# A change to a kernel

A Trainium2 kernel in raw Bass. Each change is traced through the code before it is run; then its result is given, and at the end why.

## The inputs

From the reference program:

~~~python
kernel_name = 'mk_audio_tower_d1_tok_audfeat2048_r4_b63ad5'
~~~

The reference program's inputs, by name, type and shape:

~~~text
x: float32 [128, 375, 64]
L0_tok_W: float32 [1024, 512]
L0_tok_b: float32 [512]
L0_tok_g1: float32 [1024]
L0_tok_b1: float32 [1024]
L0_tok_g2: float32 [512]
L0_tok_b2: float32 [512]
L0_attn_Wq: float32 [512, 16, 128]
L0_attn_Wk: float32 [512, 4, 128]
L0_attn_Wv: float32 [512, 4, 128]
L0_attn_Wo: float32 [2048, 512]
L0_ffn_gate_w: float32 [512, 8]
L0_ffn_w1: float32 [8, 512, 448]
L0_ffn_w2: float32 [8, 448, 512]
L0_ffn_w3: float32 [8, 512, 448]
L0_ffn_sw1: float32 [512, 448]
L0_ffn_sw2: float32 [448, 512]
L0_ffn_sw3: float32 [512, 448]
L0_ffn_expert_bias: float32 [8]
~~~

## The kernel

This version passes the check below. Parts that the changes do not touch are left out, as marked.

~~~python
from contextlib import ExitStack
import numpy as np
import concourse.bass as bass
from concourse import mybir
ALU = mybir.AluOpType
ACT = mybir.ActivationFunctionType
AX = mybir.AxisListType
F32 = mybir.dt.float32
F32R = mybir.dt.float32r
U32 = mybir.dt.uint32
P = 128
BATCH, FRAMES, FEAT, TIN = 128, 375, 64, 16
NPATCH = FRAMES // TIN
IN_DIM = TIN * FEAT
DIM = 512
TOK = BATCH * NPATCH
WSEQ = 16
WT = WSEQ * NPATCH
WIN = TOK // WT
ROWS = [128, 128, WT - 256]
TPW = len(ROWS)
KC = DIM // P
XC = IN_DIM // P
EPS_TOK = 1e-6
EPS_LN = 1e-5
def pieces(j):
    out, n, end = [], 128 * j, 128 * j + ROWS[j]
# ... lines 28 to 36 left out
def rows_of(i):
    return ROWS[i % TPW]
# ... lines 39 to 59 left out
def tokenise(nc, x, W, b, g1, b1, g2, b2, ident, h_sb, normed_t):
    with ExitStack() as ctx:
        def sb(name, shape, dt=F32):
            return ctx.enter_context(nc.sbuf_tensor(name, shape, dt))
        def sem(name):
            return ctx.enter_context(nc.semaphore(name))
# ... lines 66 to 90 left out
        xt_ps = ctx.enter_context(nc.psum_tensor("xt_ps", [P, 4, KC, P], F32))
        acc = ctx.enter_context(nc.psum_tensor("acc", [P, 2, DIM], F32))
        ht_ps = ctx.enter_context(nc.psum_tensor("ht_ps", [P, 2, KC, P], F32))
# ... lines 94 to 104 left out
        var_ready = [sem(f"var_ready{i}") for i in range(3)]
# ... lines 106 to 151 left out
        def _(pool):
# ... lines 153 to 159 left out
            for c in range(XC):
                pool.tensor_scalar(b1_wide[:, c, :], zeros[:], b1_col[:, c:c + 1], None, ALU.add)\
                    .then_inc(b1_spread, 1)
            def power(n, at):
                i, R, N = at[1] % 3, rows_of(at[1]), number(at)
                col = slice(i, i + 1)
                pool.wait_ge(mv_done[n], N + 1)
                pool.tensor_tensor(ve[n][0:R, col], mv[n][0:R, i, 1:2], eps[0:R, n:n + 1], ALU.add)\
                    .then_inc(var_ready[n], 1)
# ... lines 169 to 171 left out
                pool.wait_ge(var_ready[n], N + 1)
# ... lines 173 to 180 left out
            def store(at):
                (u, i), j = at, at[1] % TPW
                pool.wait_ge(ht_lo_done, number(at) + 1)
                pool.dma_start(normed_t[u * 2 + i // TPW, :, :, :, 128 * j:128 * j + ROWS[j]],
                             ht[:, i % 3, :, :, 0:ROWS[j]].bitcast(F32)).then_inc(ht_stored[i % 3], 16)
# ... lines 186 to 193 left out
        def _(act):
# ... lines 195 to 205 left out
            def patches_high(at):
# ... lines 207 to 209 left out
                for half in range(2):
                    act.wait_ge(xt_done, 2 * number(at) + half + 1)
                    act.copy(xt_hi[:, i % 2, half * KC:half * KC + KC, 0:R],
                             xt_ps[:, 2 * (i % 2) + half, :, 0:R]).then_inc(xt_hi_done, 1)
            def h_high(at):
# ... lines 215 to 218 left out
                act.copy(ht[:, i % 3, 0, :, 0:R], ht_ps[:, i % 2, :, 0:R]).then_inc(ht_hi_done, 1)
# ... lines 220 to 236 left out
        def _(pe):
            pe.wait_ge(b1_spread, XC)
            for c in range(XC):
                pe.wait_ge(w_in[c], 16)
                mm = pe.matmul(acc[:, 0, :], b1_wide[:, c, :], w_raw[:, c, :], start=c == 0, stop=c == XC - 1)
            mm.then_inc(bias_mm, 1)
            def patches_t(at):
                i, R = at[1], rows_of(at[1])
                pe.wait_ge(xhat_ready, number(at) + 1)
                for half in range(2):
                    if not first(at, 2):
                        pe.wait_ge(xt_lo_done, 2 * (number(at) - 2) + half + 1)
                    for c in range(KC):
                        k = half * KC + c
                        mm = pe.transpose(xt_ps[:, 2 * (i % 2) + half, c, 0:R],
                                          xin[0:R, i % 3, k * P:k * P + P], ident[0:R, 0:R])
                    mm.then_inc(xt_done, 1)
            def project(at):
# ... lines 255 to 260 left out
                for c in range(XC):
                    if first(at, 1):
                        pe.wait_ge(w_ready, c + 1)
                    for lhs, rhs in ((xt_hi, w_hi), (xt_lo, w_hi), (xt_hi, w_lo)):
                        mm = pe.matmul(acc[0:R, i % 2, :], lhs[:, i % 2, c, 0:R], rhs[:, c, :],
                                       start=c == 0 and lhs is xt_hi and rhs is w_hi,
                                       stop=c == XC - 1 and rhs is w_lo)
                mm.then_inc(acc_done, 1)
            def h_t(at):
# ... lines 270 to 273 left out
                for c in range(KC):
                    mm = pe.transpose(ht_ps[:, i % 2, c, 0:R], norm3[0:R, i % 2, c * P:c * P + P],
                                      ident[0:R, 0:R])
                mm.then_inc(ht_done, 1)
# ... lines 278 to 286 left out
        def _(dve):
            def weights_low():
# ... lines 289 to 293 left out
                dve.tensor_tensor(bias_row[:], acc[:, 0, :], bias_row[:], ALU.add).then_inc(bias_ready, 1)
# ... lines 295 to 306 left out
            def step(u, i):
# ... lines 308 to 311 left out
                if at := back(u, i, XHAT + 1):
                    k, R = at[1] % 2, rows_of(at[1])
                    for half in range(2):
                        dve.wait_ge(xt_hi_done, 2 * number(at) + half + 1)
                        chunks = slice(half * KC, half * KC + KC)
# ... lines 317 to 320 left out
                if at := projected:
                    k, R = at[1] % 2, rows_of(at[1])
                    dve.wait_ge(acc_done, number(at) + 1)
                    dve.tensor_tensor(proj[0:R, k, :], acc[0:R, k, :], bias_row[0:R, :], ALU.add)\
# ... lines 325 to 340 left out
                if at := to_h:
                    k, s, R = at[1] % 2, at[1] % 3, rows_of(at[1])
                    dve.wait_ge(centred, number(at) + 1)
                    dve.scalar_tensor_tensor(h_sb[0:R, number(at), :], proj[0:R, k, :], rstd[1][0:R, s:s + 1],
                                             b2_row[0:R, :], ALU.mult, ALU.add).then_inc(h_ready, 1)
# ... lines 346 to 355 left out
HEADS, KV_HEADS, HD = 16, 4, 128
REP = HEADS // KV_HEADS
GSEQ = 4
GT = GSEQ * NPATCH
GPW = WSEQ // GSEQ
QW = REP * HD
WCOLS = QW + 2 * HD + DIM
WPART = WCOLS // 2
EPS_QK = 1e-6
MASKED = -16384.0
BF16 = mybir.dt.bfloat16
TURNS = KV_HEADS * WIN // 2
TURNS_HEAD = WIN // 2
def attend(nc, Wq, Wk, Wv, Wo, ident, h_sb, normed_t):
    with ExitStack() as ctx:
        def sb(name, shape, dt=F32):
            return ctx.enter_context(nc.sbuf_tensor(name, shape, dt))
        def sem(name):
            return ctx.enter_context(nc.semaphore(name))
        w_raw = sb("aw_raw", [P, WPART])
        w_hi = sb("aw_hi", [P, 2, KC, WCOLS], F32R)
        w_lo = sb("aw_lo", [P, 2, KC, WCOLS], F32R)
        hn = sb("hn", [P, 2, 2, KC, WT], F32R)
        scratch = sb("scratch", [P, 2 * WPART])
        squares = scratch[:, 0:QW]
        rden = scratch[:, QW:QW + REP * GT]
        o_norm = scratch[:, QW + REP * GT:QW + 2 * REP * GT]
        normed = sb("normed", [P, 2, QW])
        ssq = sb("ssq", [P, 4, REP])
        var = sb("var", [P, 4, REP])
        rs = sb("rs", [P, 4, REP])
        minus_half = sb("aminus_half", [P, REP])
        q_t = sb("q_t", [P, 2, REP, WT], F32R)
        k_t = sb("k_t", [P, 2, WT], F32R)
        v = sb("v", [GT, 2, GPW, HD], F32R)
        e = sb("e", [GT, 2, REP * GT])
        p_hi = sb("p_hi", [GT, 2, REP * GT], F32R)
        p_lo = sb("p_lo", [GT, 2, REP * GT], F32R)
# ... lines 394 to 401 stand in the diff
        o_ps = ctx.enter_context(nc.psum_tensor("o_ps", [P, DIM], F32))
        den_ps = ctx.enter_context(nc.psum_tensor("den_ps", [P, DIM], F32))
        consts = sem("aconsts")
        mask_steps = sem("mask_steps")
        first_in = [sem(f"afirst_in{c}") for c in range(4)]
        w_in = sem("aw_in")
        w_hi_done = sem("aw_hi_done")
        w_lo_done = sem("aw_lo_done")
# ... lines 410 to 416 stand in the diff
        turned = sem("turned")
        turned_hi = sem("turned_hi")
        turned_lo = sem("turned_lo")
        v_hi_done = sem("v_hi_done")
        v_lo_done = sem("v_lo_done")
        scores_done = sem("scores_done")
        exp_done = sem("exp_done")
        p_hi_done = sem("p_hi_done")
        p_lo_done = sem("p_lo_done")
# ... lines 426 to 433 stand in the diff
        out_done = sem("out_done")
        h_added = sem("h_added")
        first_raw = [w_raw[:], normed[:].rearrange("p a n -> p (a n)")[:, 0:WPART], scratch[:, 0:WPART],
                     scratch[:, WPART:2 * WPART]]
        RAWS = len(first_raw)
        FIRST_PARTS = [(c, half) for half in range(2) for c in range(KC)]
        K = 1
        TILE_AT = [0, None, 1, 2]
        def count(at):
            return at[0] * 2 + at[1]
        def first_step(at, n=1):
            return isinstance(at[0], int) and count(at) < n
        def steps(eng, step):
            def both(u, i):
                step(earlier(u, i, 0, TURNS, 2), earlier(u, i, 1, TURNS, 2))
            run_steps(eng, TURNS, 2, 1, both)
        def slot(at):
            return at[0] // TURNS_HEAD % 2
        def part_source(head, c, half):
            rows = bass.ds(c * P, P)
            if half == 0:
                return [(0, Wq[rows, bass.ds(head * REP, REP), :].rearrange("p h d -> p (h d)"), QW),
                        (QW, Wk[rows, bass.ds(head, 1), :].rearrange("p h d -> p (h d)"), HD)]
            return [(0, Wv[rows, bass.ds(head, 1), :].rearrange("p h d -> p (h d)"), HD),
                    (HD, Wo[bass.ds((head * REP + c) * P, P), :], DIM)]
        def next_part(at):
            u, i = at
            return (u // TURNS_HEAD + 1) % 2, u % TURNS_HEAD, slice(i * WPART, i * WPART + WPART)
        block = ctx.enter_context(nc.Block())
        @block.sync
        def _(sp):
            def load_hn(at):
                u, i = at
                if not first_step(at, 2):
# ... lines 468 to 476 left out
            def load_part(head, c, half):
                for col, src, n in part_source(head, c, half):
                    sp.dma_start(w_raw[:, col:col + n], src).then_inc(w_in, 16)
            def step(front, rear):
                if front:
                    if not first_step(front):
# ... lines 483 to 488 left out
        def _(pool):
            pool.memset(minus_half[:], -0.5).then_inc(consts, 1)
            pool.memset(ones[:].bitcast(F32), 1.0).then_inc(consts, 1)
            pool.tensor_copy(ident_b[:], ident[0:GT, 0:GT]).then_inc(consts, 1)
            pool.memset(mask[:], 0.0).then_inc(mask_steps, 1)
            for j in range(GSEQ):
                part = mask[:, :, j * NPATCH:j * NPATCH + NPATCH]
                for side, (base, sign) in enumerate(((-j * NPATCH, 1), (j * NPATCH + NPATCH - 1, -1))):
                    pool.wait_ge(mask_steps, 1 + 2 * j + side)
                    pool.affine_select(out=part, in_=part, compare_op=ALU.is_ge, fill=MASKED, base=base,
                                       pattern=[[0, REP], [0, NPATCH]], channel_multiplier=sign)\
                        .then_inc(mask_steps, 1)
            pool.wait_ge(consts, 3)
            def step(front, rear):
                if front:
                    for s in range(4):
                        R = GT if s == K else ROWS[TILE_AT[s]]
                        pool.wait_ge(var_ready, 4 * count(front) + s + 1)
                        pool.tensor_tensor(rs[0:R, s, :], var[0:R, s, :], minus_half[0:R, :], ALU.pow)\
                            .then_inc(rs_ready, 1)
            steps(pool, step)
        @block.scalar
        def _(act):
            for n, (c, half) in enumerate(FIRST_PARTS):
                cols = slice(half * WPART, half * WPART + WPART)
                act.wait_ge(first_in[n % RAWS], 32 * (n // RAWS + 1))
                act.copy(w_hi[:, 0, c, cols], first_raw[n % RAWS]).then_inc(w_hi_done, 1)
            def step(front, rear):
                f, r = front and count(front), rear and count(rear)
                def exponent(g):
                    act.wait_ge(scores_done, 4 * r + g + 1)
                    if g >= 2 or not first_step(rear):
                        act.wait_ge(p_lo_done, 4 * r + g - 1)
                    act.activation(e[:, g % 2, :], turn_ps[0:GT, g % 2, 0:REP * GT], ACT.Exp,
                                   scale=float(HD) ** -0.5).then_inc(exp_done, 1)
                    if g >= 2 or not first_step(rear):
                        act.wait_ge(pv_done, 4 * r + g - 1)
                    act.wait_ge(exp_done, 4 * r + g + 1)
                    act.copy(p_hi[:, g % 2, :], e[:, g % 2, :]).then_inc(p_hi_done, 1)
# ... lines 528 to 553 stand in the diff
                        act.wait_ge(out_done, TPW * r)
                    act.copy(o_t[:, 0, :, g * GT:g * GT + GT], o_norm[:].rearrange("p (h t) -> p h t", h=REP))\
                        .then_inc(o_hi_done, 1)
                def turned_high(s):
                    act.wait_ge(turned, 4 * f + s + 1)
                    if rear:
                        act.wait_ge(scores_done, 4 * r + 4)
                    if s == K:
                        act.copy(k_t[:, 0, :], turn_ps[:, s % 2, 0:WT]).then_inc(turned_hi, 1)
                    else:
                        j, R = TILE_AT[s], ROWS[TILE_AT[s]]
                        act.copy(q_t[:, 0, :, j * P:j * P + R],
                                 turn_ps[:, s % 2, 0:REP * R].rearrange("p (h t) -> p h t", h=REP))\
                            .then_inc(turned_hi, 1)
                if rear:
                    exponent(0)
                    exponent(1)
                if front:
# ... lines 572 to 592 stand in the diff
                    values_high()
                    for s in range(1, 4):
                        turned_high(s)
                    into, c, cols = next_part(front)
                    act.wait_ge(w_in, 32 * (f + 1))
                    if rear:
                        act.wait_ge(out_done, TPW * (r + 1))
                    act.copy(w_hi[:, bass.ds(into, 1), bass.ds(c, 1), cols].rearrange("p a b n -> p (a b n)"), w_raw[:])\
                        .then_inc(w_hi_done, 1)
            steps(act, step)
        @block.tensor
        def _(pe):
            pe.wait_ge(mask_steps, 1 + 2 * GSEQ)
            pe.wait_ge(consts, 3)
            def products(out, pairs, start, stop):
                for n, (lhs, rhs) in enumerate(pairs):
                    mm = pe.matmul(out, lhs, rhs, start=start and n == 0, stop=stop and n == len(pairs) - 1)
                return mm
            def weights(at, c, cols):
                return [w[:, bass.ds(slot(at), 1), c, cols].rearrange("p a n -> p (a n)") for w in (w_hi, w_lo)]
            def step(front, rear):
                f, r = front and count(front), rear and count(rear)
                def query(j, chunks=range(KC)):
                    i, R = front[1], ROWS[j]
                    if j == 0:
                        pe.wait_ge(hn_in[i], 16 * (front[0] + 1))
                        if not first_step(front):
                            pe.wait_ge(w_lo_done, 2 * KC + (front[0] // TURNS_HEAD) * WIN)
                    if j < 2 and rear and not first_step(rear):
                        pe.wait_ge(h_added, TPW * (r - 1) + 2 + j)
                    if j == 2:
                        pe.wait_ge(normalised, 4 * f + 1)
                    for c in chunks:
                        if j == 0 and first_step(front):
                            pe.wait_ge(w_lo_done, c + 1)
                        hi, lo = (hn[:, i, k, c, j * P:j * P + R] for k in range(2))
                        w, wl = weights(front, c, slice(0, QW))
                        mm = products(proj_ps[0:R, j % 2, :], ((hi, w), (lo, w), (hi, wl)), c == 0, c == KC - 1)
                    if KC - 1 in chunks:
                        mm.then_inc(raw_done, 1)
                def keys_values(g, chunks=range(KC)):
                    i = front[1]
                    if g == 0 and 0 in chunks and rear:
                        pe.wait_ge(v_lo_done, f)
                        pe.wait_ge(normalised, 4 * (f - 1) + K + 1)
                    if g == 0 and first_step(front):
                        pe.wait_ge(w_lo_done, 2 * KC)
                    for c in chunks:
                        hi, lo = (hn[:, i, k, c, g * GT:g * GT + GT] for k in range(2))
                        w, wl = weights(front, c, slice(QW, QW + 2 * HD))
                        mm = products(kv_ps[0:GT, g, :], ((hi, w), (lo, w), (hi, wl)), c == 0, c == KC - 1)
                    if g == GPW - 1:
                        mm.then_inc(raw_done, 1)
                def turn(s):
                    R = GT if s == K else ROWS[TILE_AT[s]]
                    pe.wait_ge(normalised, 4 * f + s + 1)
                    if s < 2 and rear:
                        pe.wait_ge(exp_done, 4 * r + 3 + s)
                    if s >= 2:
                        pe.wait_ge(turned_lo, 4 * f + s - 1)
                    for n in range(REP):
                        mm = pe.transpose(turn_ps[:, s % 2, n * R:n * R + R], normed[0:R, s % 2, n * HD:n * HD + HD],
                                          ident[0:R, 0:R])
                    mm.then_inc(turned, 1)
                def scores(g):
                    if g == 0:
                        pe.wait_ge(turned_lo, 4 * r + 4)
                    if g >= 2:
                        pe.wait_ge(exp_done, 4 * r + g - 1)
                    out = turn_ps[0:GT, g % 2, 0:REP * GT]
                    pe.matmul(out, ident_b[:], mask[:].rearrange("p h t -> p (h t)"), start=True, stop=False)
                    k_hi, k_lo = (k_t[:, k, g * GT:g * GT + GT] for k in range(2))
                    q_hi, q_lo = (q_t[:, k, :, g * GT:g * GT + GT] for k in range(2))
                    products(out, ((k_hi, q_hi), (k_lo, q_hi), (k_hi, q_lo)), False, True).then_inc(scores_done, 1)
                def attended(g):
                    pe.wait_ge(p_lo_done, 4 * r + g + 1)
                    if g == 0:
                        pe.wait_ge(v_lo_done, r + 1)
# ... lines 671 to 689 stand in the diff
                        pe.wait_ge(o_lo_done, 4 * r + 4)
                    if j < 2 and front:
                        pe.wait_ge(normalised, 4 * f + 3 + j)
                    elif j < 2:
                        pe.wait_ge(h_added, TPW * r)
                    else:
                        pe.wait_ge(h_added, TPW * r + 1)
                    for c in range(REP):
                        hi, lo = (o_t[:, k, c, j * P:j * P + R] for k in range(2))
                        w, wl = weights(rear, c, slice(QW + 2 * HD, WCOLS))
                        mm = products(proj_ps[0:R, (j + 1) % 2, :], ((hi, w), (lo, w), (hi, wl)), c == 0, c == REP - 1)
                    mm.then_inc(out_done, 1)
                if rear:
                    scores(0)
                    scores(1)
                if front:
                    query(0)
                if rear:
                    attended(0)
# ... lines 709 to 716 stand in the diff
                if rear:
                    attended(1)
# ... lines 719 to 726 stand in the diff
                if rear:
# ... lines 728 to 743 stand in the diff
                if rear:
                    output(0)
                if front:
                    turn(2)
                if rear:
                    output(1)
                if front:
                    turn(3)
                if rear:
                    output(2)
            steps(pe, step)
        @block.vector
        def _(dve):
            for n, (c, half) in enumerate(FIRST_PARTS):
                cols = slice(half * WPART, half * WPART + WPART)
                dve.wait_ge(w_hi_done, n + 1)
                dve.tensor_tensor(w_lo[:, 0, c, cols], first_raw[n % RAWS],
                                  w_hi[:, 0, c, cols].bitcast(F32), ALU.subtract).then_inc(w_lo_done, 1)
            def step(front, rear):
                f, r = front and count(front), rear and count(rear)
                def probs_low(g):
                    dve.wait_ge(p_hi_done, 4 * r + g + 1)
                    dve.tensor_tensor(p_lo[:, g % 2, :], e[:, g % 2, :], p_hi[:, g % 2, :].bitcast(F32), ALU.subtract)\
                        .then_inc(p_lo_done, 1)
# ... lines 768 to 776 stand in the diff
                    R = GT if s == K else ROWS[TILE_AT[s]]
                    dve.wait_ge(rs_ready, 4 * f + s + 1)
                    if s >= 2 or not first_step(front):
                        dve.wait_ge(turned, 4 * f + s - 1)
                    raw = kv_ps[0:GT, :, 0:HD] if s == K else \
                        proj_ps[0:R, TILE_AT[s] % 2, :].rearrange("p (h d) -> p h d", h=REP)
                    dve.tensor_tensor(normed[0:R, s % 2, :].rearrange("p (h d) -> p h d", h=REP), raw,
                                      rs[0:R, s, :].unsqueeze(2).broadcast_to([R, REP, HD]), ALU.mult)\
                        .then_inc(normalised, 1)
                def values_low():
                    dve.wait_ge(v_hi_done, f + 1)
                    dve.tensor_tensor(v[:, 1], kv_ps[0:GT, :, HD:2 * HD], v[:, 0].bitcast(F32), ALU.subtract)\
                        .then_inc(v_lo_done, 1)
# ... lines 790 to 800 stand in the diff
                def out_low(g):
                    dve.wait_ge(o_hi_done, 4 * r + g + 1)
                    cols = slice(g * GT, g * GT + GT)
                    dve.tensor_tensor(o_t[:, 1, :, cols], o_norm[:].rearrange("p (h t) -> p h t", h=REP),
                                      o_t[:, 0, :, cols].bitcast(F32), ALU.subtract).then_inc(o_lo_done, 1)
                def turned_low(s):
                    dve.wait_ge(turned_hi, 4 * f + s + 1)
                    if s == K:
                        dve.tensor_tensor(k_t[:, 1, :], turn_ps[:, s % 2, 0:WT], k_t[:, 0, :].bitcast(F32),
                                          ALU.subtract).then_inc(turned_lo, 1)
                    else:
                        j, R = TILE_AT[s], ROWS[TILE_AT[s]]
                        cols = slice(j * P, j * P + R)
                        dve.tensor_tensor(q_t[:, 1, :, cols],
                                          turn_ps[:, s % 2, 0:REP * R].rearrange("p (h t) -> p h t", h=REP),
                                          q_t[:, 0, :, cols].bitcast(F32), ALU.subtract).then_inc(turned_lo, 1)
                def add(j):
                    R = ROWS[j]
                    tile = h_sb[0:R, bass.ds((rear[0] % TURNS_HEAD) * TPU + rear[1] * TPW + j, 1), :]\
                        .rearrange("p a n -> p (a n)")
                    dve.wait_ge(out_done, TPW * r + j + 1)
                    dve.tensor_tensor(tile, proj_ps[0:R, (j + 1) % 2, :], tile, ALU.add).then_inc(h_added, 1)
                if rear:
                    probs_low(0)
                    probs_low(1)
                if front:
                    sums(0)
                if rear:
                    reciprocals(0)
                if front:
                    normalise(0)
                if rear:
# ... lines 833 to 839 left out
                if front:
                    sums(K)
                if rear:
                    reciprocals(2)
                if front:
                    normalise(K)
# ... lines 846 to 857 left out
                if front:
# ... lines 859 to 862 left out
                    turned_low(K)
                if rear:
                    add(0)
                if front:
                    turned_low(2)
                if rear:
                    add(1)
                if front:
                    turned_low(3)
                if rear:
                    add(2)
                if front:
                    into, c, cols = next_part(front)
                    dve.wait_ge(w_hi_done, 2 * KC + f + 1)
                    hi, lo = (w[:, bass.ds(into, 1), bass.ds(c, 1), cols].rearrange("p a b n -> p (a b n)")
                              for w in (w_hi, w_lo))
                    dve.tensor_tensor(lo, w_raw[:], hi.bitcast(F32), ALU.subtract).then_inc(w_lo_done, 1)
            steps(dve, step)
EXPERTS, HID = 8, 448
MC = -(-HID // P)
HCS = [min(P, HID - m * P) for m in range(MC)]
# ... lines 884 to 887 left out
PARTS = [(0, "up", slice(0, HID)), (HID, "gate", slice(MAIN, HID)), (GATE_AT, "gate", slice(0, MAIN))]
def products_of(m):
    if m == MC - 1:
        return [slice(MAIN, MAIN + P)]
    return [slice(at + m * P, at + m * P + P) for at in (0, GATE_AT)]
# ... lines 893 to 896 left out
TILES = WIN * TPW
# ... lines 898 to 900 left out
def route_and_share(nc, gate_w, bias, sw1, sw2, sw3, ident, h_sb, normed_t, rows, table, slots, expert_of):
    with ExitStack() as ctx:
        def sb(name, shape, dt=F32):
            return ctx.enter_context(nc.sbuf_tensor(name, shape, dt))
        def sem(name):
            return ctx.enter_context(nc.semaphore(name))
# ... lines 907 to 946 left out
        raw = sb("sraw", [P, KC, 2 * HID])
# ... lines 948 to 957 left out
        ht_ps = ctx.enter_context(nc.psum_tensor("fht_ps", [P, KC, P], F32))
        gate_ps = ctx.enter_context(nc.psum_tensor("gate_ps", [P, DIM], F32))
        gu_ps = ctx.enter_context(nc.psum_tensor("gu_ps", [P, 2, 2, DIM], F32))
        y_ps = ctx.enter_context(nc.psum_tensor("y_ps", [P, 2, DIM], F32))
# ... lines 962 to 970 left out
        var_ready = sem("fvar_ready")
# ... lines 972 to 1014 left out
        def _(sp):
            sp.dma_start(gate[:], gate_w.rearrange("(c p) e -> p c e", p=P)).then_inc(consts_in, 16)
            sp.dma_start(bias_row[:], bias.partition_broadcast(P)).then_inc(consts_in, 16)
            for at, w, cols in PARTS:
                sp.dma_start(raw[:, :, at:at + cols.stop - cols.start],
# ... lines 1020 to 1037 left out
            def step(u, i, v):
# ... lines 1039 to 1047 left out
                elif not (known(u) and u == SHARED) and i == MC:
# ... lines 1049 to 1059 left out
        def _(pool):
# ... lines 1061 to 1080 left out
            pool.affine_select(out=last, in_=last, compare_op=ALU.is_gt, fill=0.0, base=ROWS[-1], pattern=[[0, WIN]],
# ... lines 1082 to 1086 left out
            def step(u, i, v):
                if at := back(u, i, 0):
                    k, R, N = at[1] % 3, rows_of(at[1]), number(at)
                    col = slice(k, k + 1)
                    pool.wait_ge(mv_done, N + 1)
                    pool.tensor_tensor(ve[0:R, col], mv[0:R, k, 1:2], eps[0:R, :], ALU.add).then_inc(var_ready, 1)
                    pool.tensor_tensor(shift[0:R, col], mv[0:R, k, 0:1], minus_one[0:R, :], ALU.mult)\
                        .then_inc(shift_steps, 1)
                    pool.wait_ge(var_ready, N + 1)
# ... lines 1096 to 1103 left out
            for n in range(TILES):
                R = ROWS[n % TPW]
# ... lines 1106 to 1111 left out
        def _(act):
            act.wait_ge(consts_in, 32)
            act.copy(gate_parts[:, :, 0, :], gate[:]).then_inc(gate_hi_done, 1)
# ... lines 1115 to 1122 left out
            def high(at):
# ... lines 1124 to 1128 left out
                act.copy(ht[:, i % 3, 0, :, 0:R], ht_ps[:, :, 0:R]).then_inc(ht_hi_done, 1)
# ... lines 1130 to 1135 left out
            def hidden_high(v, m):
# ... lines 1137 to 1139 left out
                act.copy(hid_hi[0:HCS[m], m, :], hidden[0:HCS[m], m % 2, :]).then_inc(hid_hi_done, 1)
            def step(u, i, v):
# ... lines 1142 to 1151 left out
                if known(u) and u == 0 and i >= TPU - 2:
                    if i == TPU - 2:
                        act.wait_ge(w_in, 16 * 5)
                    for c in ((0, 1), (2, 3))[i - (TPU - 2)]:
                        act.copy(w13_hi[:, c, :], raw[:, c, :]).then_inc(w_hi_done, 1)
                if known(u) and u == 1 and i < MC:
                    act.copy(w2_hi[0:HCS[i], i, :], raw2[0:HCS[i], i, :]).then_inc(w_hi_done, 1)
# ... lines 1159 to 1166 left out
        def _(pe):
            pe.wait_ge(gate_ready, 1)
            def turn(at):
# ... lines 1170 to 1173 left out
                for c in range(KC):
                    mm = pe.transpose(ht_ps[:, c, 0:R], norm[0:R, i % 3, c * P:c * P + P], ident[0:R, 0:R])
                mm.then_inc(ht_done, 1)
            def gates(at):
# ... lines 1178 to 1181 left out
                for c in range(KC):
                    for k in range(2):
                        mm = pe.matmul(gate_ps[0:R, 0:2 * EXPERTS], ht[:, i % 3, k, c, 0:R],
                                       gate_parts[:, c].rearrange("p k e -> p (k e)"), start=c == 0 and k == 0,
                                       stop=c == KC - 1 and k == 1)
                mm.then_inc(gate_done, 1)
            def gate_and_up(v, m):
# ... lines 1189 to 1194 left out
                for k, cols in enumerate(products_of(m)):
                    for c in range(KC):
                        x_hi, x_lo = (xt[:, slot_of(v), s, c, :] for s in range(2))
                        w, wl = w13_hi[:, c, cols], w13_lo[:, c, cols]
                        for q, (lhs, rhs) in enumerate(((w, x_hi), (wl, x_hi), (w, x_lo))):
                            mm = pe.matmul(gu_ps[:, m % 2, k, 0:WT], lhs, rhs, start=c == 0 and q == 0,
                                           stop=c == KC - 1 and q == 2)
                mm.then_inc(gu_done, 1)
            def down(v, j):
                R, tok = ROWS[j], slice(j * P, j * P + ROWS[j])
# ... lines 1205 to 1208 left out
                for c in range(MC):
# ... lines 1210 to 1212 left out
                    for q, (lhs, rhs) in enumerate(((h, w2_hi), (hl, w2_hi), (h, w2_lo))):
                        mm = pe.matmul(y_ps[0:R, j % 2, :], lhs, rhs[0:HCS[c], c, :], start=c == 0 and q == 0,
                                       stop=c == MC - 1 and q == 2)
                mm.then_inc(y_done, 1)
            def step(u, i, v):
# ... lines 1218 to 1221 left out
                if v is not None:
                    if i < MC:
                        gate_and_up(v, i)
                    elif i == MC:
# ... lines 1226 to 1230 left out
            def count_ranks():
# ... lines 1232 to 1234 left out
                for t in range(TILES - 1):
                    after = TILES - 1 - t
                    mm = pe.matmul(ranks_ps[:, t + 1:TILES, :], ones_b[:],
                                   both[:, t, :].unsqueeze(1).broadcast_to([P, after, EXPERTS]), start=False,
                                   stop=t == TILES - 2)
                mm.then_inc(ranks_done, 1)
# ... lines 1241 to 1249 left out
        def _(dve):
# ... lines 1251 to 1262 left out
            def add(v, j):
                R = ROWS[j]
                tile = h_sb[0:R, bass.ds(v * TPW + j, 1), :].rearrange("p a n -> p (a n)")
                dve.wait_ge(y_done, TPW * v + j + 1)
                dve.tensor_tensor(tile, y_ps[0:R, j % 2, :], tile, ALU.add).then_inc(h_added, 1)
            def step(u, i, v):
                m = i - 1
                piece = v is not None and 0 <= m < MC
                if at := back(u, i, LOGITS):
                    dve.wait_ge(gate_done, number(at) + 1)
                    R = rows_of(at[1])
                    dve.tensor_reduce(logits[0:R, bass.ds(number(at), 1), :].rearrange("p a e -> p (a e)"),
                                      gate_ps[0:R, 0:2 * EXPERTS].rearrange("p (k e) -> p e k", k=2), AX.X, ALU.add)\
                        .then_inc(logits_ready, 1)
                if v is not None and i == 0 and not (known(v) and v == 0):
                    add(v - 1, 1)
                    add(v - 1, 2)
                if v is not None and i == TPU - 1:
                    add(v, 0)
# ... lines 1282 to 1298 left out
                if known(u) and u == 0 and i >= TPU - 2:
                    for c in ((0, 1), (2, 3))[i - (TPU - 2)]:
                        dve.wait_ge(w_hi_done, c + 1)
                        dve.tensor_tensor(w13_lo[:, c, :], raw[:, c, :], w13_hi[:, c, :].bitcast(F32), ALU.subtract)\
# ... lines 1303 to 1312 left out
            def over_experts(a):
                return a.unsqueeze(2).broadcast_to(grid)
            def over_tiles(a):
                return a.unsqueeze(1).broadcast_to(grid)
# ... lines 1317 to 1321 left out
            then(dve.tensor_reduce(best[:], logits[:], AX.X, ALU.max))
            dve.tensor_tensor(work[:], logits[:], over_experts(best[:]), ALU.subtract).then_inc(centred, 1)
            dve.wait_ge(exp_done, 1)
            then(dve.tensor_reduce(best[:], scores[:], AX.X, ALU.add))
            then(dve.reciprocal(slot_f[:], best[:]))
            then(dve.tensor_tensor(scores[:], scores[:], over_experts(slot_f[:]), ALU.mult))
            then(dve.tensor_tensor(work[:], scores[:], over_tiles(bias_row[:]), ALU.add))
            add(SHARED - 1, 1)
            add(SHARED - 1, 2)
# ... lines 1331 to 1333 left out
            for k in range(2):
                hidden_parts(SHARED, k)
                then(dve.tensor_reduce(best[:], work[:], AX.X, ALU.max))
                then(dve.tensor_tensor(key[:], work[:], over_experts(best[:]), ALU.is_equal))
                then(dve.tensor_tensor(key[:], key[:], over_tiles(falling[:]), ALU.mult))
                then(dve.tensor_reduce(best[:], key[:], AX.X, ALU.max))
                then(dve.tensor_tensor(chosen[k][:], key[:], over_experts(best[:]), ALU.is_equal))
                if k == 0:
                    then(dve.scalar_tensor_tensor(work[:], chosen[0][:], -3e38, work[:], ALU.mult, ALU.add))
                then(dve.tensor_tensor(chosen[k][:], chosen[k][:], over_experts(valid[:]), ALU.mult))
            hidden_parts(SHARED, 2)
            then(dve.tensor_tensor(key[:], chosen[0][:], chosen[1][:], ALU.add))
            dve.tensor_copy(both[:], key[:]).then_inc(counts_ready, 1)
            then(dve.tensor_reduce(counts[:], key[:].rearrange("p t e -> p e t"), AX.X, ALU.add))
            dve.tensor_copy(per_row[:], counts[:]).then_inc(counts_ready, 1)
            hidden_parts(SHARED, 3)
            for k in range(2):
                then(dve.tensor_tensor(work[:], chosen[k][:], scores[:], ALU.mult))
                then(dve.tensor_reduce(payload[:, :, k, 1].bitcast(F32), work[:], AX.X, ALU.add))
            add(SHARED, 0)
# ... lines 1354 to 1357 left out
            then(dve.tensor_tensor(over[:], counts[:].unsqueeze(2).broadcast_to(wide),
                                   limits[:].unsqueeze(1).broadcast_to(wide), ALU.is_gt))
            then(dve.tensor_reduce(blocks[:], over[:], AX.X, ALU.add))
            then(dve.tensor_copy(upto[:], blocks[:]))
            for n in range(1, EXPERTS):
                then(dve.tensor_tensor(upto[:, n:n + 1], upto[:, n - 1:n], blocks[:, n:n + 1], ALU.add))
            then(dve.tensor_tensor(start[:], upto[:], blocks[:], ALU.subtract))
            then(dve.tensor_scalar(start[:], start[:], float(SLOTS), None, ALU.mult))
            then(dve.tensor_tensor(rank[:], ranks_ps,
                                   over_tiles(start[:]), ALU.add))
            for k in range(2):
                then(dve.tensor_tensor(work[:], chosen[k][:], rank[:], ALU.mult))
                then(dve.tensor_reduce(slot_f[:], work[:], AX.X, ALU.add))
# ... lines 1371 to 1373 left out
            then(dve.tensor_tensor(passed[:], block_no[:].unsqueeze(2).broadcast_to(wide),
                                   upto[:].unsqueeze(1).broadcast_to(wide), ALU.is_ge))
            then(dve.tensor_reduce(expert_f[:], passed[:], AX.X, ALU.add))
            dve.tensor_scalar(expert_of[:], expert_f[0:1, :], float(EXPERTS - 1), None, ALU.min).then_inc(slots_ready, 1)
            dve.tensor_scalar(turnstile[:, 0:1], turnstile[:, 0:1], 1.0, None, ALU.mult).then_inc(slots_ready, 1)
            add(SHARED, 1)
            add(SHARED, 2)
            for v in range(SHARED + 1, WIN):
                for m in range(MC):
                    hidden_parts(v, m)
                for j in range(TPW):
                    add(v, j)
def run_experts(nc, w1, w2, w3, ident, rows, table, expert_of, routed_out):
    with ExitStack() as ctx:
        def sb(name, shape, dt=F32):
            return ctx.enter_context(nc.sbuf_tensor(name, shape, dt))
        def sem(name):
            return ctx.enter_context(nc.semaphore(name))
        HALVES = SLOTS // P
        w13 = {"up": w3, "gate": w1}
        raw = sb("eraw", [P, KC, 2 * HID])
# ... lines 1395 to 1409 left out
        xt_ps = ctx.enter_context(nc.psum_tensor("ext_ps", [P, HALVES, KC, P], F32))
        gu_ps = ctx.enter_context(nc.psum_tensor("egu_ps", [P, MC, 2, SLOTS], F32))
        y_ps = ctx.enter_context(nc.psum_tensor("ey_ps", [P, HALVES, DIM], F32))
# ... lines 1413 to 1443 left out
        def _(sp):
            def step(after, front, rear):
                if after:
                    f = count(after)
                    e = sp.value_load(expert_of[0:1, bass.ds(f, 1)], min_val=0, max_val=EXPERTS - 1)
                    for c in range(KC):
                        if not is_first(after):
                            sp.wait_ge(w_lo_done, KC * (f - 1) + c + 1)
                        for at, w, cols in PARTS:
                            sp.dma_start(raw[:, c, at:at + cols.stop - cols.start],
# ... lines 1454 to 1480 left out
        def _(act):
            def step(after, front, rear):
                f, r = front and count(front), rear and count(rear)
                def weights(at, c):
# ... lines 1485 to 1488 left out
                    act.copy(w13_hi[:, i, c], raw[:, c]).then_inc(w_hi_done, 1)
# ... lines 1490 to 1493 left out
                    act.copy(w2_hi[0:HCS[c], i, c, :], raw2[0:HCS[c], c, :]).then_inc(w_hi_done, 1)
                def rows_high(half):
                    act.wait_ge(turned, HALVES * f + half + 1)
                    act.copy(xt_hi[:, front[1], :, half * P:half * P + P], xt_ps[:, half]).then_inc(turned_hi, 1)
# ... lines 1498 to 1502 left out
                def hidden_high(m):
# ... lines 1504 to 1506 left out
                    act.copy(hid_hi[0:HCS[m], m, :], hidden[0:HCS[m], m % 2, :]).then_inc(hid_hi_done, 1)
                def take(half):
# ... lines 1509 to 1511 left out
                    act.copy(y[:, half, :], y_ps[:, half, :]).then_inc(y_taken, 1)
# ... lines 1513 to 1536 left out
        def _(pe):
            def step(after, front, rear):
                f, r = front and count(front), rear and count(rear)
                def gate_and_up(m):
# ... lines 1541 to 1545 left out
                    for k, cols in enumerate(products_of(m)):
                        for c in range(KC):
# ... lines 1548 to 1550 left out
                            for q, (lhs, rhs) in enumerate(((w, xt_hi), (wl, xt_hi), (w, xt_lo))):
                                mm = pe.matmul(gu_ps[:, m, k, :], lhs, rhs[:, i, c, :], start=c == 0 and q == 0,
                                               stop=c == KC - 1 and q == 2)
                    mm.then_inc(gu_done, 1)
                def turn(half):
# ... lines 1556 to 1559 left out
                    for c in range(KC):
                        mm = pe.transpose(xt_ps[:, half, c, :], gathered[:, i, half, c * P:c * P + P], ident[:])
                    mm.then_inc(turned, 1)
                def down(c):
# ... lines 1564 to 1567 left out
                    for half in range(HALVES):
                        tok = slice(half * P, half * P + P)
                        h, hl = hid_hi[0:HCS[c], c, tok], hid_lo[0:HCS[c], c, tok]
                        for q, (lhs, rhs) in enumerate(((h, w2_hi), (hl, w2_hi), (h, w2_lo))):
                            mm = pe.matmul(y_ps[:, half, :], lhs, rhs[0:HCS[c], i, c, :], start=c == 0 and q == 0,
                                           stop=c == MC - 1 and q == 2)
                        if c == MC - 1:
                            mm.then_inc(y_done, 1)
                    if c < MC - 1:
                        mm.then_inc(down_done, 1)
# ... lines 1578 to 1588 left out
        def _(dve):
            def step(after, front, rear):
                f, r = front and count(front), rear and count(rear)
                def weights(at, c):
                    i = at[1]
                    dve.wait_ge(w_hi_done, 2 * (KC * count(at) + c + 1))
                    dve.tensor_tensor(w13_lo[:, i, c], raw[:, c], w13_hi[:, i, c].bitcast(F32), ALU.subtract)
# ... lines 1596 to 1604 left out
                def rows_low(half):
                    dve.wait_ge(turned_hi, HALVES * f + half + 1)
                    i, cols = front[1], slice(half * P, half * P + P)
# ... lines 1608 to 1633 left out
def combine(nc, h_sb, slots, routed_out, out):
    RING = 4
    flat = out.rearrange("b p d -> (b p) d")
    with ExitStack() as ctx:
# ... lines 1638 to 1643 left out
        def _(pool):
            for n in range(TILES):
                R = ROWS[n % TPW]
# ... lines 1647 to 1653 left out
        def _(dve):
            for n in range(TILES):
                R = ROWS[n % TPW]
                dve.wait_ge(picked_in[n % RING], 32 * (n // RING + 1))
                for k in range(2):
                    if k:
                        dve.wait_ge(added, 2 * n + 1)
                    dve.tensor_tensor(h_sb[0:R, n, :], h_sb[0:R, n, :], picked[0:R, n % RING, k, :], ALU.add)\
                        .then_inc(added, 1)
        @block.sync
        def _(sp):
            for n in range(TILES):
                w, j = divmod(n, TPW)
                sp.wait_ge(added, 2 * n + 2)
                sp.dma_start(flat[w * WT + P * j:w * WT + P * j + ROWS[j], :], h_sb[0:ROWS[j], n, :])\
                    .then_inc(stored, 16)
            sp.wait_ge(stored, 16 * TILES)
def build(nc, x, W, b, g1, b1, g2, b2, Wq, Wk, Wv, Wo, gate_w, w1, w2, w3, sw1, sw2, sw3, bias, out):
# ... lines 1672 to 1675 left out
    with ExitStack() as ctx:
        ident = ctx.enter_context(nc.sbuf_tensor("ident", [P, P], F32))
        h_sb = ctx.enter_context(nc.sbuf_tensor("h_sb", [P, WIN * TPW, DIM], F32))
        constants(nc, ident)
        tokenise(nc, x, W, b, g1, b1, g2, b2, ident, h_sb, normed_t)
        attend(nc, Wq, Wk, Wv, Wo, ident, h_sb, normed_t)
        slots = ctx.enter_context(nc.sbuf_tensor("slots", [P, 2, TILES], U32))
        expert_of = ctx.enter_context(nc.sbuf_tensor("expert_of", [1, BLOCKS], U32))
        route_and_share(nc, gate_w, bias, sw1, sw2, sw3, ident, h_sb, normed_t, rows, table, slots, expert_of)
        run_experts(nc, w1, w2, w3, ident, rows, table, expert_of, routed_out)
        combine(nc, h_sb, slots, routed_out, out)
def constants(nc, ident):
    with nc.semaphore("cleared") as cleared, nc.Block() as block:
        @block.gpsimd
        def _(pool):
            pool.memset(ident[:], 0.0).then_inc(cleared, 1)
            pool.wait_ge(cleared, 1)
            pool.affine_select(out=ident[:], in_=ident[:], compare_op=ALU.not_equal, fill=1.0, base=0,
# ... lines 1694 to 1710 left out
~~~

## The check

Each version is built for the chip and then run in the instruction-level simulator with its race detector on. The run must end, and the outputs must be finite and agree with the reference within bounds. A version can fail by a data race, a semaphore race, a deadlock, NaN or inf, wrong values, a read of memory that it has not written, or a refusal by the build. The simulator fills memory that was never written with NaN and refuses most reads of bytes that still belong to an earlier tile.

## Change 1, to the kernel above

~~~diff
--- before.py
+++ after.py
@@ -394,8 +394,7 @@
         o_t = sb("o_t", [P, 2, REP, WT], F32R)
         ident_b = sb("ident_b", [GT, GT], BF16)
         mask = sb("mask", [GT, REP, GT], BF16)
-        ones = sb("ones", [GT, 2], F32R)
-        rden_col = sb("rden_col", [GT, REP])
+        ones = sb("ones", [GT, P], F32R)
         kv_ps = ctx.enter_context(nc.psum_tensor("kv_ps", [P, GPW, 2 * HD], F32))
         proj_ps = ctx.enter_context(nc.psum_tensor("proj_ps", [P, 2, DIM], F32))
         turn_ps = ctx.enter_context(nc.psum_tensor("turn_ps", [P, 2, DIM], F32))
@@ -410,7 +409,6 @@
         hn_in = [sem(f"hn_in{i}") for i in range(2)]
         raw_done = sem("raw_done")
         squared = sem("squared")
-        summed = sem("summed")
         var_ready = sem("avar_ready")
         rs_ready = sem("rs_ready")
         normalised = sem("normalised")
@@ -426,8 +424,6 @@
         pv_done = sem("pv_done")
         den_done = sem("den_done")
         rden_ready = sem("rden_ready")
-        rden_spread = sem("rden_spread")
-        rden_taken = sem("rden_taken")
         o_norm_ready = sem("o_norm_ready")
         o_hi_done = sem("o_hi_done")
         o_lo_done = sem("o_lo_done")
@@ -528,26 +524,23 @@
                 def square(s):
                     act.wait_ge(raw_done, 4 * f + s + 1)
                     if s or not first_step(front):
-                        act.wait_ge(summed, 4 * f + s)
-                    else:
+                        act.wait_ge(squared, 4 * f + s)
+                    if not first_step(front):
+                        act.wait_ge(var_ready, 4 * (f - 1) + s + 1)
+                    elif s == 0:
                         act.wait_ge(w_lo_done, 2 * KC)
-                    if s == K:
-                        act.activation(squares[0:GT, :].rearrange("p (g d) -> p g d", g=GPW), kv_ps[0:GT, :, 0:HD],
-                                       ACT.Square).then_inc(squared, 1)
-                    else:
-                        j = TILE_AT[s]
-                        act.activation(squares[0:ROWS[j], :], proj_ps[0:ROWS[j], j % 2, :], ACT.Square)\
-                            .then_inc(squared, 1)
+                    R = GT if s == K else ROWS[TILE_AT[s]]
+                    for n in range(REP):
+                        raw = kv_ps[0:GT, n, 0:HD] if s == K else \
+                            proj_ps[0:R, TILE_AT[s] % 2, n * HD:n * HD + HD]
+                        taken = act.activation(squares[0:R, n * HD:n * HD + HD], raw, ACT.Square,
+                                               accum_out=ssq[0:R, s, n:n + 1])
+                    taken.then_inc(squared, 1)
                 def values_high():
                     if rear:
                         act.wait_ge(pv_done, 4 * r + 4)
                     act.wait_ge(normalised, 4 * f + K + 1)
                     act.copy(v[:, 0], kv_ps[0:GT, :, HD:2 * HD]).then_inc(v_hi_done, 1)
-                def take_reciprocals(g):
-                    act.wait_ge(rden_spread, 4 * r + g + 1)
-                    if g or not first_step(rear):
-                        act.wait_ge(o_norm_ready, 4 * r + g)
-                    act.copy(rden[:], den_ps[:, 0:REP * GT]).then_inc(rden_taken, 1)
                 def out_high(g):
                     act.wait_ge(o_norm_ready, 4 * r + g + 1)
                     if g == 0 and not first_step(rear):
@@ -572,21 +565,17 @@
                     square(0)
                 if rear:
                     exponent(2)
-                    take_reciprocals(0)
                     out_high(0)
                     exponent(3)
-                    take_reciprocals(1)
                     out_high(1)
                 if front:
                     square(K)
                 if rear:
-                    take_reciprocals(2)
                     out_high(2)
                 if front:
                     square(2)
                     turned_high(0)
                 if rear:
-                    take_reciprocals(3)
                     out_high(3)
                 if front:
                     square(3)
@@ -671,19 +660,9 @@
                     if g or not first_step(rear):
                         pe.wait_ge(o_norm_ready, 4 * r + g)
                     hi, lo = p_hi[:, g % 2, :], p_lo[:, g % 2, :]
-                    for n in range(REP):
-                        head = slice(n * GT, n * GT + GT)
-                        mm = products(den_ps[0:GT, REP * GT + 2 * n:REP * GT + 2 * n + 2],
-                                      ((hi[:, head], ones[:]), (lo[:, head], ones[:])), True, True)
-                    mm.then_inc(den_done, 1)
+                    products(den_ps[:, 0:REP * GT], ((ones[:], hi), (ones[:], lo)), True, True).then_inc(den_done, 1)
                     products(o_ps[:, 0:REP * GT], ((v[:, 0, g, :], hi), (v[:, 0, g, :], lo), (v[:, 1, g, :], hi)),
                              True, True).then_inc(pv_done, 1)
-                def spread(g):
-                    pe.wait_ge(rden_ready, 4 * r + g + 1)
-                    for n in range(REP):
-                        mm = pe.transpose(den_ps[:, n * GT:n * GT + GT],
-                                          rden_col[:, n:n + 1].broadcast_to([GT, P]), ident[0:GT, 0:GT])
-                    mm.then_inc(rden_spread, 1)
                 def output(j):
                     R = ROWS[j]
                     if j == 0:
@@ -709,8 +688,6 @@
                     scores(2)
                 if front:
                     keys_values(0, range(0, 1))
-                if rear:
-                    spread(0)
                 if front:
                     keys_values(0, range(1, KC))
                     keys_values(1)
@@ -719,8 +696,6 @@
                     scores(3)
                 if front:
                     keys_values(2, range(0, 1))
-                if rear:
-                    spread(1)
                 if front:
                     keys_values(2, range(1, KC))
                     keys_values(3)
@@ -728,16 +703,12 @@
                     attended(2)
                 if front:
                     query(1, range(0, 2))
-                if rear:
-                    spread(2)
                 if front:
                     query(1, range(2, KC))
                 if rear:
                     attended(3)
                 if front:
                     turn(0)
-                if rear:
-                    spread(3)
                 if front:
                     query(2)
                     turn(K)
@@ -768,9 +739,6 @@
                 def sums(s):
                     R = GT if s == K else ROWS[TILE_AT[s]]
                     dve.wait_ge(squared, 4 * f + s + 1)
-                    dve.tensor_reduce(ssq[0:R, s, :], squares[0:R, :].rearrange("p (h d) -> p h d", h=REP), AX.X,
-                                      ALU.add).then_inc(summed, 1)
-                    dve.wait_ge(summed, 4 * f + s + 1)
                     dve.tensor_scalar(var[0:R, s, :], ssq[0:R, s, :], 1.0 / HD, EPS_QK, ALU.mult, ALU.add)\
                         .then_inc(var_ready, 1)
                 def normalise(s):
@@ -790,11 +758,11 @@
                 def reciprocals(g):
                     dve.wait_ge(den_done, 4 * r + g + 1)
                     if g or not first_step(rear):
-                        dve.wait_ge(rden_spread, 4 * r + g)
-                    dve.reciprocal(rden_col[:], den_ps[0:GT, REP * GT:REP * GT + 2 * REP:2]).then_inc(rden_ready, 1)
+                        dve.wait_ge(o_norm_ready, 4 * r + g)
+                    dve.reciprocal(rden[:], den_ps[:, 0:REP * GT]).then_inc(rden_ready, 1)
                 def divide(g):
                     dve.wait_ge(pv_done, 4 * r + g + 1)
-                    dve.wait_ge(rden_taken, 4 * r + g + 1)
+                    dve.wait_ge(rden_ready, 4 * r + g + 1)
                     if g or not first_step(rear):
                         dve.wait_ge(o_lo_done, 4 * r + g)
                     dve.tensor_tensor(o_norm[:], o_ps[:, 0:REP * GT], rden[:], ALU.mult).then_inc(o_norm_ready, 1)
~~~

### Trace

1. Hunks in order.
- Buffers: `ones` grows from [GT, 2] to [GT, P] F32R, and `rden_col` goes.
- Semaphores `summed`, `rden_spread` and `rden_taken` go.
- ACT `square(s)`: four `Square` activations with `accum_out` into `ssq`, waits on `squared`, `var_ready` and `w_lo_done`. `take_reciprocals` goes with its four calls.
- PE `attended`: one denominator product into `den_ps[:, 0:REP * GT]`. `spread` goes with its four calls.
- DVE `sums`: the reduce goes.
- DVE `reciprocals` writes `rden` directly, and `divide` waits on `rden_ready`.

2. Constants. NPATCH = 375 // 16 = 23, WT = 368, WIN = 8, ROWS = [128, 128, 112], GT = 92, REP = 4, REP*GT = 368, HD = 128, GPW = 4, KC = 4, WPART = 640.

3. Space in attend, bytes per partition:
- ident 512, h_sb 24*512*4 = 49152, together 49664.
- w_raw 2560, w_hi and w_lo 81920: 134144.
- hn 23552: 157696. scratch 5120: 162816. normed 4096: 166912.
- ssq, var, rs 192 and minus_half 16: 167120.
- q_t 11776, k_t 2944, v 4096: 185936.
- e, p_hi, p_lo 8832: 194768. o_t 11776: 206544.
- ident_b 184, mask 736, ones 512: 207976.

The Trainium skill's SBUF page gives about 208 KiB usable. That leaves about 4,800 bytes. PSUM is unchanged: kv 2 banks, proj 2, turn 2, o 1, den 1, eight in all.

4. Is the new denominator product legal and right? lhsT is `ones[:]` [92, 128], rhs is `hi` [92, 368], both F32R. The output is [128, 368], 1472 bytes in one bank. The result is the column sum of hi plus lo, repeated in all 128 partitions, with column h*GT + t. `products(..., True, True)` gives start on the first pair and stop on the second. `ones` is filled whole by `pool.memset(ones[:].bitcast(F32), 1.0)`, and PE has `pe.wait_ge(consts, 3)`. `o_ps` uses the same column order, so `o_ps * rden` divides matching entries. The values are the same as the old sum, reciprocal and transpose.

5. Can attended(g) overwrite `den_ps` under the reciprocal? For r = 0, g = 0 nothing precedes it. For g = 1 PE waits `o_norm_ready` >= 1. That increment comes from divide(0), which waited `rden_ready` >= 1, so reciprocals(0) has finished its read. For r = 5, g = 0 the wait is 20, with the same chain through divide(3) of r = 4. The DVE read waits `den_done` >= 4r+g+1. The bank is never touched by two engines at once.

6. `rden` now has DVE as writer and reader. RAW: divide(g) waits `rden_ready` >= 4r+g+1, as the Vector page requires for a read after a write on one engine. WAR: reciprocals(g) waits `o_norm_ready` >= 4r+g, the previous divide. Could that wait hang because divide(g-1) stands later in DVE's queue? Lines 833 to 839 and 846 to 857 are left out, so the full order is not visible. Still, reciprocals(g) waits `den_done` 4r+g+1 first, and attended(g) itself needs `o_norm_ready` >= 4r+g. The new wait is implied by one already present, so it adds no cycle.

7. Aliasing of `scratch`. squares is 0:512, rden 512:880, o_norm 880:1248, all within 1280 and disjoint. `first_raw[2]` is 0:640 and `first_raw[3]` 640:1280. First trip of square(0): `act.wait_ge(w_lo_done, 2 * KC)`, 8 increments, so all DVE reads of the raw parts are over, and ACT's own reads preceded them through `w_hi_done`. `rden` is first written in a rear step, after DVE waited on `squared`, which follows that ACT wait. Nothing stale is overwritten.

8. square(s) waits, by hand. f = 0: s = 0 waits raw_done 1 and w_lo_done 8. s = 1 waits raw_done 2 and squared 1, s = 3 waits squared 3. f = 1, s = 0: squared 4 and var_ready 1. s = 3: squared 7, var_ready 4. For f = 5, s = 2: squared 22, var_ready 19. `var_ready` rises once per sums in order 0, K, 2, 3, so the value 4(f-1)+s+1 means that the previous step's read of `ssq[:, s, :]` is done. The WAR on ssq is ordered, and the discarded squares have no reader besides ACT's next overwrite, ordered by `squared`.

9. Only the fourth activation increments `squared`. Are the first three accumulator writes covered? DVE reads all four columns after the wait. The Trainium skill's PSUM page calls the ScalarE queue strict FIFO and says attached updates fire on completion. The three earlier instructions precede the fourth on that queue, and they write disjoint slices of squares and distinct ssq columns. This rests on in-order completion on one engine, the weakest link seen, but not a contradiction.

10. Shapes in square. s = K: `kv_ps[0:GT, n, 0:HD]` with n = 0..3 matches GPW = 4, and ssq column n is group n, which normalise broadcasts over `kv_ps[0:GT, :, 0:HD]`. Otherwise R = 128 or 112, and proj columns n*128 to n*128+128. accum_out is [R, 1] F32. ScalarE may read PSUM, and the activation tables page says the accumulator output sums fp32 results along the free dimension. sums scales by 1/HD as before. Every ssq entry read was written.

11. Bank sharing of the raw tiles. proj slot 0 is overwritten by query(2) after `normalised` 4f+1. That follows rs_ready, var_ready and squared of s = 0, so all four reads are over. output(0) writes slot 1 after `normalised` 4f+3, that is s = 2. keys_values(0) waits `normalised` 4(f-1)+K+1 and v_lo_done f. values_high reads kv after normalised K+1.

12. Removed blocks and what their waits protected. spread waited rden_ready, covering `den_ps`, now held by o_norm_ready (step 5). take_reciprocals waited o_norm_ready before rewriting rden, now in reciprocals. out_high keeps its own o_norm_ready wait. o_norm is protected by `o_lo_done`, which follows `o_hi_done`, so both readers are done. p_hi is rewritten after pv_done, and p_lo after p_hi_done, which follows it. The den product stands before the pv product on PE, whose matmuls complete in order, so pv_done covers its reads too.

13. Deadlock around the loop. ACT: out_high(0) needs divide(0), which needs square(0), issued earlier, then the Pool power and attended(0). square(K) needs the keys product, which PE reaches after attended(1), and that needs only o_norm_ready 4r+1. out_high(2) and out_high(3) keep their old places with fewer producers. The only added cross-engine edge, var_ready of the previous step, points backward. With front absent at the end, square is not called.

14. Weighing. No fault came out. The riskiest new access is DVE's read of all four `ssq` columns behind a single increment, closed by `taken.then_inc(squared, 1)` on a FIFO engine. Next is the direct `rden` write, closed by `dve.wait_ge(o_norm_ready, 4 * r + g)`. The forecast is that the version passes.

Verdict before the run: it passes the check (chance of passing: 86 in 100).

### Result

The version passed the check. It also gave the right result on a Trainium2 chip.

## Why change 1 passed

A near version failed with a data race:

~~~text
RaceCondition: Single-core race (core 0)
WRITE(scratch) without proper synchronization with prior op WRITE(scratch) which is Activation instruction #137, but this WRITE is only synchronized with Activation instructions through #136.
Prior Instruction I-2282 : ACT Activation wait:S[aw_lo_done]>=8 out=[dt.float32@scratch_set:[[1280, 128], [1, 128]], dt.float32@ssq_set:[[16, 128], [1, 1]]] in=[dt.float32@proj_ps_set:[[1024, 128], [1, 128]], 0, 1, 0] func=ActivationFunctionType.Square 
[cut]
~~~

From that version to this one:

~~~diff
--- before.py
+++ after.py
@@ -524,4 +524,6 @@
                 def square(s):
                     act.wait_ge(raw_done, 4 * f + s + 1)
+                    if s or not first_step(front):
+                        act.wait_ge(squared, 4 * f + s)
                     if not first_step(front):
                         act.wait_ge(var_ready, 4 * (f - 1) + s + 1)
~~~

The easiest place to break was the `squares` slice of `scratch`. It is now only the discarded elementwise output of `ACT.Square`; the sums go to `ssq` through `accum_out`. Once the DVE reduce and `summed` were gone, nothing else on the first step ordered `square(K)` after `square(0)`, and both write the same columns. `act.wait_ge(squared, 4 * f + s)` does: the fourth activation of the previous call carries `taken.then_inc(squared, 1)`.

The near version lacks exactly that wait. Its message names a WRITE(scratch) after the WRITE(scratch) of I-2282. That prior instruction has `S[aw_lo_done]>=8`, 128 columns and an accumulator into `ssq`, so it is the first activation of `square(0)` on the first step. The later write is likely the first activation of `square(K)`, which there waited only on `raw_done`. The `var_ready` wait cannot replace it: it is skipped on the first step, and later names the same `s` one step back.

The deciding rule comes from the message: the checker wants a wait or an explicit drain between overlapping writes of two ScalarE instructions, even though both are on one engine. The ScalarE queue being strict FIFO did not satisfy it.

`rden` and `den_ps` are held by the `o_norm_ready`, `rden_ready` and `den_done` waits.

The trace in hindsight. The forecast was right. Step 8 decided it: its waits, 1 and 3 on the first step, 4 and 7 at f = 1, and 22 at f = 5, are right, and it names the overwrite as "ordered by `squared`". Step 14 ranked the `ssq` read as riskiest; the near run points at the `scratch` overwrite instead.
Step 13 is false in "that needs only o_norm_ready 4r+1": attended(1) also has `pe.wait_ge(p_lo_done, 4 * r + g + 1)`, which is 4r+2. No cycle follows.
The space total in step 3 recounts to 207976, leaving about 4,800 bytes.
The result settles the doubt of step 9 about one increment for four accumulator writes, and that of step 6, which touched left-out DVE lines.

To carry over. When an activation's accumulator output replaces a separate reduce, its discarded elementwise output is still a write: check that a wait or an explicit drain orders each reuse of that scratch, even when one engine makes all the writes.
